# A change to a kernel

A Trainium2 kernel in raw Bass. Each change is traced through the code before it is run; then its result is given, and at the end why.

## The inputs

From the reference program:

~~~python
kernel_name = 'mk_seq_postln_d1_jaxref_r4_7b5d95'
~~~

The reference program's inputs, by name, type and shape:

~~~text
L0_attn_x: float32 [32, 512, 256]
L0_attn_norm1_g: float32 [256]
L0_attn_norm1_b: float32 [256]
L0_attn_in_proj_w: float32 [1024, 256]
L0_attn_conv_w: float32 [512, 1, 4]
L0_attn_conv_b: float32 [512]
L0_attn_x_proj_w: float32 [48, 512]
L0_attn_dt_proj_w: float32 [512, 16]
L0_attn_dt_proj_b: float32 [512]
L0_attn_A_log: float32 [512, 16]
L0_attn_D_param: float32 [512]
L0_attn_out_proj_w: float32 [256, 512]
L0_attn_norm2_g: float32 [256]
L0_attn_norm2_b: float32 [256]
L0_attn_mlp_w1: float32 [512, 256]
L0_attn_mlp_b1: float32 [512]
L0_attn_mlp_w2: float32 [256, 512]
L0_attn_mlp_b2: float32 [256]
L0_ffn_gate_w: float32 [8, 256]
L0_ffn_wg: float32 [8, 128, 256]
L0_ffn_wu: float32 [8, 128, 256]
L0_ffn_wd: float32 [8, 256, 128]
L0_ffn_sg: float32 [128, 256]
L0_ffn_su: float32 [128, 256]
L0_ffn_sd: float32 [256, 128]
~~~

## The kernel

This version passes the check below. Parts that the changes do not touch are left out, as marked.

~~~python
import numpy as np
import concourse.bass as bass
from concourse import mybir
from contextlib import ExitStack
TICKS = 64
def group_sizes(n):
    sizes = []
    for size in (1, 1, 2, 4):
        if n > size:
            sizes.append(size)
            n -= size
    while n:
        sizes.append(min(6, n))
        n -= sizes[-1]
    return sizes[::-1]
AT = {
    "ACT_experts": [125.8349, 126.2786, 128.6914, 129.7322, 133.1345, 133.8168, 136.4565, 138.5684, 141.2255,
        141.2472, 144.8707, 145.174, 146.9989, 148.4336, 152.7768, 154.8916, 157.6147, 160.6303, 161.7127, 162.675,
        167.7438, 168.8768, 173.6123, 175.3521],
    "ACT_finish": [152.1132, 152.6474, 152.6474, 152.8346, 154.7691, 154.7881, 154.9777, 155.2449, 156.499, 156.6221,
        156.6221, 156.6963, 167.925, 168.5433, 169.0152, 169.4621, 169.7055, 169.7055, 170.3904, 170.668, 171.6446,
        171.7721, 173.8009, 174.6068, 192.2694, 194.3961, 194.7513, 196.7923, 197.6055, 199.4175, 199.7463, 200.386,
        201.1541, 201.2197, 201.5376, 201.785],
    "ACT_last": [107.1123, 116.7949, 116.7949, 131.1987, 141.6344, 142.5618, 147.3554, 151.5879],
    "ACT_post": [59.3965, 60.1443, 63.0546, 65.8279, 69.3411, 77.8748, 77.8748, 81.4013, 81.9118, 82.2819, 82.2926,
        82.3115, 82.6169, 83.3936, 83.3936, 83.3936, 84.2319, 85.1166, 86.0537, 87.6693, 87.8289, 89.4347, 90.6136,
        99.1203, 99.394, 99.396, 99.5945, 100.4081, 100.7634, 102.4723, 104.3582, 105.6663, 106.7327, 115.2447],
    "ACT_pre": [-65.1461, -63.1291, -63.1187, -63.1029, -53.689, -53.6722, -49.1052, -48.5693, -36.2662, -32.658,
        -32.658, -32.658, -32.0232, -30.8933, -29.7844, -24.7518, -22.9343, -20.4077, -19.1469, -15.9836, -12.9013,
        -10.9534, -8.0251, -6.698, -4.5746, -2.5485],
    "ACT_results": [127.6933, 127.7841, 130.6684, 131.5627, 136.3698, 136.3805, 139.4378, 140.2409, 142.205, 143.4423,
        146.4957, 146.8542, 150.9572, 151.1166, 156.7845, 157.511, 160.8959, 161.3598, 166.1856, 167.2765, 170.7426,
        171.2678, 188.65, 189.8016],
    "ACT_scan": [1.2711, 2.5095, 3.9792, 4.1104, 6.1659, 7.9768, 9.0613, 9.2763, 9.8665, 9.9742, 10.9098, 11.3361,
        12.7585, 13.2356, 15.356, 16.7908, 17.2465, 18.898, 19.1393, 20.6466, 22.7598, 23.3205, 26.6696, 26.7809,
        26.8144, 27.1105, 27.2571, 27.8078, 29.5388, 29.8702, 30.2959, 31.6193, 31.6526, 32.7694, 32.9673, 33.6968,
        34.1167, 34.3825, 34.7342, 35.6659, 35.8245, 36.9809, 37.3771, 38.7711, 41.0206, 44.1199, 46.0209, 46.0209,
        46.8662, 50.7547, 51.3412, 51.7981, 53.7278, 55.8032, 56.109, 57.0323, 58.957, 59.6344, 59.755, 60.5669,
        62.202, 63.1674, 63.3872, 64.0653],
    "ACT_weigh": [8.9569, 9.9125, 10.7999, 10.9268, 35.4955, 35.7791, 35.9923, 39.2852, 66.5383, 66.579, 66.9556,
        67.0498],
    "DVE_experts": [124.5495, 130.7561, 133.7629, 141.5548, 145.308, 146.862, 149.4881, 153.2142, 159.5503, 164.9631,
        168.4671, 181.8187],
    "DVE_last": [110.3018, 111.6538, 113.4048, 117.2133, 118.8448, 119.1272, 120.0029, 120.2287, 121.1046, 137.9085,
        138.4387, 139.1126, 140.7568, 142.141, 142.2364, 156.7821],
    "DVE_meta": [105.2965, 105.9485, 106.3418, 108.8664],
    "DVE_post": [69.7455, 72.2341, 75.7248, 76.2381, 92.2419, 92.6317, 97.5745, 97.5879, 97.7003, 101.538, 102.0096,
        102.4032, 103.2736, 103.4473, 104.1086, 104.1995, 104.3957, 104.5013, 104.7274, 108.3777],
    "DVE_pre": [-28.5863, -27.7985, -27.2958, -25.513, -24.6503, -24.1816, -22.827, -22.6127, -21.7447, -19.2908,
        -18.8837, -18.7639],
    "DVE_scan": [2.8856, 3.3697, 5.1443, 5.3951, 8.3277, 10.1239, 10.6834, 10.9708, 12.3063, 13.9807, 14.0801,
        16.7071, 17.1097, 18.2015, 18.4984, 18.7528, 19.0812, 20.1004, 20.8863, 22.136, 23.2036, 23.607, 25, 25.1497,
        25.2065, 25.4164, 25.4164, 26.1811, 27.1694, 29.0498, 29.1572, 31.2727, 32.7577, 33.3059, 33.4327, 33.4572,
        34.1568, 36.4151, 36.4525, 37.1139, 37.4361, 37.4765, 37.9421, 42.3549, 47.3854, 47.8169, 48.4412, 49.1299,
        49.1299, 49.2149, 49.423, 49.5395, 50.4135, 50.4135, 50.6227, 51.4109, 52.2595, 52.3407, 57.5707, 57.6261,
        60.4432, 62.0348, 62.5827, 62.6187],
    "DVE_weigh": [14.8469, 16.3681, 17.3528, 18.6505, 18.886, 19.0624, 20.0085, 20.0085, 20.0085, 20.0085, 22.0307,
        22.5914, 23.0648, 24.6111, 24.6133, 24.6415, 25.4541, 25.7795, 26.2836, 26.6503, 29.5978, 31.0644, 31.921,
        33.2365, 33.8074, 34.7355, 34.9997, 36.2414, 37.4553, 42.3511, 42.9031, 46.0946, 46.9423, 47.5385, 48.4386,
# ... lines 60 to 79 left out
        28.0073, 29.2559, 29.3379, 31.3013, 32.0504, 33.3425, 33.7871, 35.515, 36.0286, 36.0958, 36.1561, 36.3942,
        37.7964, 38.0229, 39.6471, 42.843, 45.8825, 46.6202, 46.6525, 46.7521, 47.8315, 48.487, 49.4249, 49.4418,
        51.4789, 53.5166, 53.5166, 54.5727, 55.9704, 57.6698, 57.6698, 58.2826, 58.2826, 58.7045, 59.3651, 60.0929,
        60.8813, 64.7963, 65.3476, 65.9587, 65.9677],
    "POOL_finish": [142.4813, 143.8018, 145.8918, 147.9589, 149.7381, 149.8828, 149.8912, 150.4062, 152.9036,
        155.3642, 156.2143, 156.6337, 157.4517, 160.7397, 162.0057, 162.8836, 162.937, 163.6029, 167.8808, 168.7141,
        182.6585, 184.3464, 186.0575, 188.6853, 189.1587, 195.0384, 195.6057, 197.2903, 204.1521, 205.4386],
    "POOL_post": [84.2144, 85.0196, 94.7805, 104.0407, 104.188, 105.179, 105.2564, 108.9624, 109.0313, 109.5786,
        112.2958, 114.5586],
    "POOL_pre": [-113.8685, -36.7838, -1.4233, 6.2442],
    "POOL_scan": [4.8698, 11.0045, 13.105, 13.105, 13.4985, 13.6958, 14.1761, 17.3363, 18.621, 20.9889, 24.3334,
        24.7571, 24.8867, 26.4704, 27.6871, 27.6998, 27.7724, 27.9392, 28.8263, 30.5892, 31.9724, 33.7873, 37.8974,
        38.9543, 42.7177, 52.023, 52.1201, 53.522, 55.098, 55.4401, 61.1273, 62.5238],
    "SP_B_rows": [-8.4169],
    "SP_B_spread": [-4.5568, -3.7517, 1.4447, 9.2536, 14.2377, 16.1456, 21.0567, 22.3631, 27.192, 28.3401, 35.4268,
        37.4948, 40.3712, 40.4561, 42.2539, 49.0057],
    "SP_behind": [-60.8412, 224, 410],
    "SP_clear": [-60.8312, -58.5583, -55.8551, -50.6302, -41.323, -41.323, -38.9959, -24.0274, -23.8632, -22.6523,
        -14.3152, -11.0408, -1.9789, 74.0528, 77.6396, 80.6374, 83.0428, 84.4844, 105.8878],
# ... lines 99 to 112 left out
        first = min(at, key=lambda x: (x[0], x[1]))
# ... lines 114 to 120 left out
def build(nc, a, out):
    F32, BF16 = mybir.dt.float32, mybir.dt.bfloat16
    ALU = mybir.AluOpType
    ACT = mybir.ActivationFunctionType
    AX = mybir.AxisListType
    P = 128
    NB, T, D = a["x"].shape
    DI = a["conv_w"].shape[1] * P
    NS = a["A_log"].shape[2]
    NK = a["conv_w"].shape[2]
    NE = a["gate_w"].shape[2]
    NTB, KD, CT = T // P, D // P, DI // P
    R = a["dt_proj_w"].shape[0]
    NX = R + 2 * NS
    E0 = 64
    EPS = 1e-5
    HALF = T // 2
    CH, NBB = 1, 4
    NCH = NS // CH
    STEPS = NS * CT
    NX_IN = 3
    NHB = 9
    OPENED, NACC = (0, NS // 2, NS - 1), 3
    NO = len(OPENED)
    ROW = D + 1
    WIDE = KD * 2 * P + D
    groups = group_sizes(NB)
    NG = len(groups)
    first = [sum(groups[:g]) for g in range(NG)]
# ... lines 150 to 152 left out
    NT = max(tiles)
    CAP = max(groups) * T
    ROOM = CAP + P
    ROWS = NE * ROOM + 28 * P
    NKEPT = 16
    OFF = [groups[g - 2] * T + P if g >= NG - 2 else 0 for g in range(NG)]
    before = [g - 4 if g >= NG - 2 else g - 2 for g in range(NG)]
    pairs_to = [sum(tiles[:g + 1]) // 2 for g in range(NG)]
    PERIODS, PAIRS_MAX, FINS_MAX, NR = NB + 3, 12, 3, 3
    pairs_in, fins_in = [[None] * PAIRS_MAX for _ in range(PERIODS)], [[None] * FINS_MAX for _ in range(PERIODS)]
    ended, finished = 0, 0
    for b in range(first[0] + groups[0] - 1, PERIODS):
        g = min(sum(first[g] + groups[g] - 1 <= b for g in range(NG)), NG - 1)
        waiting = pairs_to[g - 1] - ended
        left = max(groups[g] - (b - first[g] + 1), 1)
        take = min(waiting, PAIRS_MAX, -(-waiting // left))
        ready = sum(groups[g] for g in range(NG - 1) if pairs_to[g] <= ended) + (groups[NG - 1] if b >= NB else 0)
        done = min(ready - finished, 1 if b < NB - 9 else 2 if b < NB - 5 else 3)
        for i in range(take):
            pairs_in[b][i * PAIRS_MAX // take] = ended + i
        for i in range(done):
            fins_in[b][i * FINS_MAX // done] = finished + i
        ended, finished = ended + take, finished + done
    group_of_pair = [g for g in range(NG) for _ in range(tiles[g] // 2)]
    ctx = ExitStack()
    with ctx:
        def sb(name, shape, dtype=F32):
            return ctx.enter_context(nc.sbuf_tensor(name, shape, dtype))
        def sem(name):
            return ctx.enter_context(nc.semaphore("s_" + name))
# ... lines 183 to 192 left out
        conv_w = sb("conv_w", [P, CT, NK])
        conv_b = sb("conv_b", [P, CT])
        dt_b = sb("dt_b", [P, CT])
        A = sb("A", [P, CT, NS])
# ... lines 197 to 202 left out
        xc = [sb(f"xc{i}", [P, CT, T]) for i in range(2)]
        dt = [sb(f"dt{i}", [P, CT, T]) for i in range(2)]
        dtx = [sb(f"dtx{i}", [P, CT, T]) for i in range(2)]
# ... lines 206 to 232 left out
        M_DT = 64
# ... lines 234 to 249 left out
        ps = [ctx.enter_context(nc.psum_tensor(f"ps{i}", [P, 512], F32)) for i in range(8)]
# ... lines 251 to 254 left out
        B_scratch = nc.dram_tensor("B_scratch", (NB, NS * T), F32, kind="Internal").ap()
        X_slots = [nc.dram_tensor(f"X_slots{i}", (ROWS, ROW), F32, kind="Internal").ap() for i in range(2)]
        Y_slots = [nc.dram_tensor(f"Y_slots{i}", (ROWS, D), F32, kind="Internal").ap() for i in range(2)]
        zeros = nc.dram_tensor("zeros", (P, 2 * ROW), F32, kind="Internal").ap()
        shared = nc.dram_tensor("shared", (NB, P, NTB * D), F32, kind="Internal").ap()
# ... lines 260 to 266 left out
        def halves(v):
            v = v[:].rearrange("p a d -> p (a d)")
            return [v[:, i * T * CT // 2:i * T * CT // 2 + WIDE] for i in range(2)]
# ... lines 270 to 272 left out
        def to_finish(f):
            if f >= NB - 2:
                return xt[f % NX_IN]
            return acc[f % 2][:, :, 0:D] if f >= NB - 4 else fx
        s_first, s_weights, s_B_out = sem("first"), sem("weights"), sem("B_out")
        s_x_in = [sem(f"x_in{i}") for i in range(NX_IN)]
        s_Y_cleared, s_zeros, s_behind = [sem(f"Y_cleared{i}") for i in range(2)], sem("zeros"), sem("behind")
        s_padded = [sem(f"padded{i}") for i in range(2)]
        s_kept, s_stored = sem("kept"), sem("stored")
        s_scattered, s_fx_in, s_gathered = sem("scattered"), sem("fx_in"), [sem(f"gathered{t}") for t in range(NTB)]
        s_xin, s_Y_out = [[sem(f"{n}{i}") for i in range(NR)] for n in ("xin", "Y_out")]
        s_wx = [sem(f"wx{i}") for i in range(2)]
        s_w_dense, s_combined = sem("w_dense"), sem("combined")
        s_B_in = [sem(f"B_in{i}") for i in range(NBB)]
        s_zeroed, s_consts, s_halved, s_A_exp = sem("zeroed"), sem("consts"), sem("halved"), sem("A_exp")
        s_negated = sem("negated")
        s_few = sem("few")
        s_bn_post, s_mean_post = sem("bn_post"), sem("mean_post")
        s_tap, s_scan, s_weighed = sem("tap"), sem("scan"), sem("weighed")
        s_silu_z, s_gated, s_diag = sem("silu_z"), sem("gated"), sem("diag")
        s_norm_fin, s_rstd_fin = [sem(n + "_fin") for n in ("norm", "rstd")]
        s_norm_mid, s_rstd_mid, s_var_mid = [sem(n + "_mid") for n in ("norm", "rstd", "var")]
        s_total = {k: sem(f"total_{k}") for k in ("pre", "mid", "fin")}
        s_less = {k: sem(f"less_{k}") for k in ("pre", "mid", "fin")}
# ... lines 297 to 302 left out
        s_tap0, s_silu_x, s_dbc, s_C_tok = sem("tap0"), sem("silu_x"), sem("dbc"), sem("C_tok")
# ... lines 304 to 317 left out
        NROUTE, NMETA = 21, 18
# ... lines 319 to 321 left out
        NFIRST = 9
        FIRST_WEIGHTS, ALL_WEIGHTS = 16 * NFIRST, 16 * (len(loads) - NFIRST + 2)
        CONSTS = 8 + (1 + len(bases)) * NE + CAP // P + NT
        CLEARS = ROWS // P // 2
        def per_batch(b, j, n):
            return b * n + j + 1
        def scans(b, n, j):
            return (b * NS + n) * CT + j + 1
        def weighs(b, n, t):
            k = sum(o <= n for o in OPENED)
            if n in OPENED:
                return s_weighed0, (b * NO + k - 1) * NTB + t + 1
            return s_weighed, (b * (NS - NO) + n - k) * NTB + t + 1
        def sums(b, n, t):
            if n == NS - 1:
                return dt[b % 2][:, t, :]
            return acc[(b * 2 + sum(o <= n for o in OPENED) - 1) % NACC][:, t, :]
        def gathers(b):
            return 2 * 16 * (b + 1)
        def stores(p, k):
            return 32 * ((p - k) // NR + 1)
        def bank(b, j):
            return psP if b else (psP, psE, psG[0], psG[1])[j]
        def empty(b, n):
            for _ in range(n):
                yield b
        block = ctx.enter_context(nc.Block())
        @block.sync
        def _(sp):
            def rows(b):
                sp.dma_start(xt[b % NX_IN][:], a["x"][b].rearrange("(t p) d -> p t d", p=P)).then_inc(
                    s_x_in[b % NX_IN], 16)
# ... lines 354 to 362 left out
            def inputs():
                for b in range(1, NB):
                    yield b
                    if b >= NX_IN:
                        sp.wait_ge(s_kept, (b - NX_IN + 1) * 16)
                    rows(b)
            def behind():
                yield 0
                sp.wait_ge(s_consts, CONSTS)
                sp.dma_start(zeros, xin[0][:].rearrange("p a d -> p (a d)")).then_inc(s_zeros, 16)
                for i in range(2):
                    yield 0
                    sp.dma_start(X_slots[i][NE * ROOM:ROWS, :].rearrange("(p a) d -> p a d", p=P), xin[0][:, 0, :].rearrange(
                        "p (o d) -> p o d", o=1).broadcast_to([P, (ROWS - NE * ROOM) // P, ROW])).then_inc(s_behind, 16)
            def clear():
                for i in range(2):
                    rows = Y_slots[i].rearrange("(p n a) d -> p n (a d)", p=P, a=2)
                    for k in range(CLEARS):
                        yield first[i] + groups[i] * k // CLEARS
                        if (i, k) == (0, 0):
                            sp.wait_ge(s_zeros, 16)
                        sp.dma_start(rows[:, k, :], zeros[:, 0:2 * D]).then_inc(s_Y_cleared[i], 16)
            def B_rows():
                for b in range(NB):
                    yield b
                    sp.wait_ge(s_dbc, b + 1)
                    sp.dma_start(B_scratch[b].rearrange("(n t) -> n t", t=T), dbc[R:R + NS, :]).then_inc(s_B_out, 16)
            def B_spread():
                for g in range(NB * NCH):
                    b, ch = divmod(g, NCH)
                    yield b
                    if g >= NBB:
                        sp.wait_ge(s_dBx, (g - NBB + 1) * CH * 2)
                    sp.wait_ge(s_B_out, 16 * (b + 1))
                    sp.dma_start(Bbc[g % NBB][:].rearrange("p n t -> p (n t)"),
                                 B_scratch[b:b + 1, ch * CH * T:(ch + 1) * CH * T].broadcast_to([P, CH * T])).then_inc(
                        s_B_in[g % NBB], 16)
            def pad(g):
                sp.wait_ge(s_meta, (g + 1) * NMETA)
                if g < 2:
                    sp.wait_ge(s_Y_cleared[g], CLEARS * 16)
                    sp.wait_ge(s_zeros, 16)
                    sp.wait_ge(s_behind, 32)
                for e in range(NE):
                    r = sp.value_load(ends[g % 2][0:1, e:e + 1], min_val=0, max_val=ROWS - P)
                    sp.dma_start(X_slots[g % 2][bass.ds(r, P), :], zeros[:, 0:ROW]).then_inc(s_padded[g % 2], 16)
            def all_rows(g):
                sp.wait_ge(s_scattered, (first[g] + groups[g]) * 2 * NTB * 16)
                sp.wait_ge(s_padded[g % 2], (g // 2 + 1) * NE * 16)
            def last():
                for e in range(NE):
                    yield NB - 1
                    if e == 0:
                        sp.wait_ge(s_scan, (NB - 1) * STEPS)
                        sp.wait_ge(s_out_mm, (NB - 1) * 2)
                        sp.wait_ge(s_kept, (NB - 2) * 16)
                    sp.dma_start(w_dense[e], a["experts"][e]).then_inc(s_w_dense, 16)
# ... lines 420 to 442 left out
            def results():
                for b in range(PERIODS):
                    for p in pairs_in[b]:
# ... lines 446 to 452 left out
                        if before[g] >= 0:
                            for t in range(NTB):
                                sp.wait_ge(s_gathered[t], gathers(first[before[g]] + groups[before[g]] - 1))
                        for i in range(2):
                            r = sp.value_load(where[g % 2][0:1, 0, tile + i:tile + i + 1], min_val=0, max_val=ROWS - P)
# ... lines 458 to 479 left out
        def _(pool):
# ... lines 481 to 496 left out
            def normed(k, n, s_var, s_rstd, s_norm, b):
                pool.wait_ge(s_total[k], (n + 1) * NTB)
                pool.tensor_scalar(less[k][:], total[k][:], -1.0 / D, None, ALU.mult).then_inc(s_less[k], 1)
                yield b
                pool.wait_ge(s_squares[k], (n + 1) * NTB)
                if n:
                    pool.wait_ge(s_norm, n * NTB)
                pool.tensor_scalar(ve[k][:], squares[k][:], 1.0 / D, EPS, ALU.mult, ALU.add).then_inc(s_var, 1)
                pool.wait_ge(s_var, n + 1)
                pool.tensor_tensor(rs[k][:], ve[k][:], m_half[:], ALU.pow).then_inc(s_rstd, 1)
                pool.wait_ge(s_rstd, n * 2 + 1)
                pool.tensor_tensor(nb[k][:], less[k][:], rs[k][:], ALU.mult).then_inc(s_rstd, 1)
            def pre():
                for b in range(NB):
                    yield b
                    yield from normed("pre", b, s_var_pre, s_rstd_pre, s_norm_pre, b)
                    for h, j0 in enumerate(range(0, CT, 2)):
                        two = slice(j0, j0 + 2)
                        yield b
                        pool.wait_ge(s_dt_ln, b + 1)
                        pool.wait_ge(s_dt_relu, per_batch(b, j0 + 1, CT))
                        pool.tensor_tensor(dt[b % 2][:, two, :], dt[b % 2][:, two, :],
                                           dtx[b % 2][:, two, :], ALU.add).then_inc(s_dt_sum, 1)
                        pool.wait_ge(s_dt_sum, per_batch(b, h, 2))
                        pool.wait_ge(s_silu_x, b + 1)
                        pool.tensor_tensor(dtx[b % 2][:, two, :], dt[b % 2][:, two, :], xc[b % 2][:, two, :],
                                           ALU.mult).then_inc(s_dtx, 1)
            def scan():
                for u in range(NB * NS * 2):
                    b, n, h = u // (2 * NS), u // 2 % NS, u % 2
                    g = b * NCH + n // CH
                    yield b
                    pool.wait_ge(s_B_in[g % NBB], (g // NBB + 1) * 16)
                    pool.wait_ge(s_dtx, per_batch(b, h, 2))
                    if u >= 3:
                        pool.wait_ge(s_scan, (u - 2) * 2)
                    pool.tensor_tensor(dBx[u % 3][:], dtx[b % 2][:, 2 * h:2 * h + 2, :],
                                       Bbc[g % NBB][:, n % CH:n % CH + 1, :].broadcast_to([P, 2, T]),
                                       ALU.mult).then_inc(s_dBx, 1)
            def post():
                for b in range(NB):
# ... lines 538 to 541 left out
                    if b:
                        pool.wait_ge(s_norm_post, b * NTB)
                    pool.tensor_scalar(ve["post"][:], mv[:, :, 1], EPS, None, ALU.add).then_inc(s_var_post, 1)
                    pool.tensor_scalar(nb["post"][:], mv[:, :, 0], -1.0, None, ALU.mult).then_inc(s_var_post, 1)
                    pool.wait_ge(s_var_post, (b + 1) * 2)
# ... lines 547 to 552 left out
                    for c in range(2):
# ... lines 554 to 557 left out
                        for t in range(NTB):
                            yield b
                            if (c, t) == (0, 0):
                                pool.wait_ge(s_slot, (b + 1) * 2)
                                pool.wait_ge(s_norm_post, (b + 1) * NTB)
                                if before[g] >= 0:
                                    pool.wait_ge(s_yo, pairs_to[before[g]] * 2)
                            if (c, t) == (1, 0):
                                pool.wait_ge(s_second, b + 1)
# ... lines 567 to 570 left out
            def finish():
                for b in range(PERIODS):
                    for f in fins_in[b]:
# ... lines 574 to 577 left out
                        for c in range(2 if f < NB - 1 else 0):
                            for t in range(NTB):
# ... lines 580 to 589 left out
                                pool.indirect_dma_start(
                                    out=to_finish(f)[:, t, :], out_offset=None, in_=Y_slots[g % 2],
                                    in_offset=bass.IndirectOffsetOnAxis(ap=slots[:, f % NKEPT, c, t:t + 1], axis=0),
                                    compute_op=ALU.add).then_inc(s_gathered[t], 16)
                        yield b
                        if f < NB - 1:
# ... lines 596 to 598 left out
                        pool.wait_ge(s_mean_post, (NB + 1) * NTB)
                        pool.tensor_scalar(ve["fin"][:], mv[:, :, 1], EPS, None, ALU.add).then_inc(s_var_last, 1)
                        pool.tensor_scalar(nb["fin"][:], mv[:, :, 0], -1.0, None, ALU.mult).then_inc(s_var_last, 1)
                        pool.wait_ge(s_var_last, 2)
# ... lines 603 to 608 left out
        def _(act):
# ... lines 610 to 612 left out
            def square(k, n, src, b, s_var, spare):
                for t in range(NTB):
                    yield b
                    if t == 0:
                        act.wait_ge(s_less[k], n + 1)
                        if n:
                            act.wait_ge(s_var, n)
                    if k == "fin" and t:
                        act.wait_ge(s_squares[k], n * NTB + t)
                    act.activation(spare(t), src(t), ACT.Square, bias=less[k][:, t:t + 1],
                                   accum_out=squares[k][:, t:t + 1]).then_inc(s_squares[k], 1)
            def pre():
                for b in range(NB):
# ... lines 626 to 643 left out
                    for k in range(KD):
                        yield b
                        if b >= 2:
                            act.wait_ge(s_y_turned, (b - 1) * CT)
                        act.wait_ge(s_xn_turned, per_batch(b, k, KD))
                        act.activation(xn[:, k, :], psP[:], ACT.Identity, scale=norm1[:, 0, k:k + 1],
                                       bias=norm1[:, 1, k:k + 1]).then_inc(s_xnT, 1)
                    for j in range(CT):
                        yield b
                        act.wait_ge(s_in_mm, per_batch(b, j, CT))
                        if b >= 2:
                            act.wait_ge(s_out_mm, (b - 1) * 2)
                        act.activation(c[:, j, :], bank(b, j)[:], ACT.Identity, scale=conv_w[:, j, NK - 1:NK],
                                       bias=conv_b[:, j:j + 1]).then_inc(s_tap0, 1)
                    yield b
                    act.wait_ge(s_tap, (b + 1) * CT * (NK - 1))
                    act.activation(c[:], c[:], ACT.Silu).then_inc(s_silu_x, 1)
                    yield b
                    act.wait_ge(s_x_mm, b + 1)
                    if b:
                        act.wait_ge(s_B_out, 16 * b)
                    act.activation(dbc, psP[0:NX, :], ACT.Copy).then_inc(s_dbc, 1)
                    yield b
                    act.wait_ge(s_C_turned, b + 1)
                    if b >= 2:
                        act.wait_ge(s_weighed, (b - 1) * (NS - NO) * NTB)
                    act.activation(C_tok[s2][:], psP[:, 0:NTB * NS].rearrange("p (t n) -> p t n", n=NS),
                                   ACT.Copy).then_inc(s_C_tok, 1)
                    for j in range(CT):
                        yield b
                        act.wait_ge(s_dt_mm, per_batch(b, j, CT))
                        act.activation(dtx[s2][:, j, :], bank(b, j)[:], ACT.Abs, bias=dt_b[:, j:j + 1]).then_inc(s_dt_abs, 1)
                        if b >= 2:
                            act.wait_ge(s_dtx, (b - 1) * 2)
                        act.activation(dt[s2][:, j, :], bank(b, j)[:], ACT.Relu, bias=dt_b[:, j:j + 1]).then_inc(s_dt_relu, 1)
                    yield b
                    act.wait_ge(s_dt_abs, (b + 1) * CT)
                    act.activation(dtx[s2][:], dtx[s2][:], ACT.Exp, scale=-1.0).then_inc(s_dt_exp, 1)
                    act.wait_ge(s_dt_exp, b + 1)
                    act.activation(dtx[s2][:], dtx[s2][:], ACT.Ln, bias=1.0).then_inc(s_dt_ln, 1)
            def scan():
                for s in range(NB * STEPS):
                    b, n, j = s // STEPS, s // CT % NS, s % CT
                    yield b
                    if s >= 2:
                        act.wait_ge(s_scan, s - 1)
                    act.wait_ge(s_dt_sum, per_batch(b, j // 2, 2))
                    act.activation(psA[s % 2][:], dt[b % 2][:, j, :], ACT.Exp, scale=A[:, j, n:n + 1]).then_inc(s_dA, 1)
            def weigh():
                for b in range(NB):
                    for k, n in enumerate(OPENED):
                        u = b * 2 + k
                        for t in range(NTB):
# ... lines 697 to 702 left out
                            act.activation(sums(b, n, t), psH[w % 2][:], ACT.Copy,
                                           scale=C_tok[b % 2][:, t, n:n + 1]).then_inc(s_weighed0, 1)
            def post():
                for b in range(NB):
                    x = xt[b % NX_IN]
                    for j in range(CT):
                        yield b
                        if (b, j) == (0, 0):
                            act.wait_ge(s_weights, ALL_WEIGHTS)
                        act.wait_ge(s_z_mm, per_batch(b, j, CT))
                        act.activation(post_tmp[:, j, :], psG[j % 2][:], ACT.Copy).then_inc(s_raw_z, 1)
                    yield b
                    act.wait_ge(s_raw_z, (b + 1) * CT)
                    act.activation(post_tmp[:], post_tmp[:], ACT.Silu).then_inc(s_silu_z, 1)
                    for t in range(NTB):
                        yield b
                        if t % 2 == 0:
                            act.wait_ge(s_out_mm, per_batch(b, t // 2, 2))
                        if t == 0 and b:
                            act.wait_ge(s_scattered, b * 2 * NTB * 16)
# ... lines 723 to 787 left out
            def results():
                for b in range(PERIODS):
                    for p in pairs_in[b]:
                        if p is None:
                            yield from empty(b, 2)
                            continue
                        for i in range(2):
                            yield b
                            act.wait_ge(s_down_e, p + 1)
                            act.activation(xin[p % NR][:, i, 0:D], psE[:, i * D:(i + 1) * D], ACT.Copy,
                                           scale=xin[p % NR][:, i, D:ROW]).then_inc(s_yo, 1)
            def last():
                for e in range(NE):
                    yield NB - 1
                    act.wait_ge(s_up_d, e + 1)
                    act.activation(hs[e][:], ps_up[e % 2][0][:], ACT.Tanh, scale=0.5).then_inc(s_tanh_d, 1)
            def finish():
                for b in range(PERIODS):
# ... lines 806 to 834 left out
        def _(pe):
            pe.wait_ge(s_first, FIRST_WEIGHTS)
            pe.wait_ge(s_consts, CONSTS)
            def pre():
                for b in range(NB):
                    xn, c = xnT[b % 2], xc[b % 2]
                    for k in range(KD):
                        yield b
                        pe.wait_ge(s_norm_pre, (b + 1) * NTB)
                        if k:
                            pe.wait_ge(s_xnT, per_batch(b, k - 1, KD))
                        elif b:
                            pe.wait_ge(s_dt_relu, b * CT)
                        for t in range(NTB):
                            i = pe.transpose(psP[:, t * P:(t + 1) * P], tok_pre[b % 2][:, t, k * P:(k + 1) * P],
                                             ident[:])
                        i.then_inc(s_xn_turned, 1)
                    for j in range(CT):
                        yield b
                        pe.wait_ge(s_xnT, (b + 1) * KD)
                        if b and j:
                            pe.wait_ge(s_tap, per_batch(b, j - 1, CT) * (NK - 1))
                        for k in range(KD):
                            i = pe.matmul(bank(b, j)[:], w_in[:, k, j * P:(j + 1) * P], xn[:, k, :], start=(k == 0),
                                          stop=(k == KD - 1))
                            if k == 0:
                                yield b
                        i.then_inc(s_in_mm, 1)
                    yield b
                    pe.wait_ge(s_silu_x, b + 1)
                    for k in range(CT):
# ... lines 866 to 875 left out
                    for j in range(CT):
# ... lines 877 to 879 left out
                        elif b:
                            pe.wait_ge(s_dt_relu, per_batch(b, j - 1, CT))
                        pe.matmul(bank(b, j)[:], w_dt0[:, j * P:(j + 1) * P], dbc0, start=True, stop=True).then_inc(
                            s_dt_mm, 1)
            def turn():
                for w in range(NB * NS * NTB):
                    n, t = divmod(w, NTB)
                    yield w // (NS * NTB)
                    if w >= 2:
                        pe.wait_ge(*weighs((w - 2) // (NS * NTB), (w - 2) // NTB % NS, (w - 2) % NTB))
                    pe.wait_ge(s_scan, n * CT + CT)
                    for j in range(CT):
                        i = pe.transpose(psH[w % 2][:, j * P:(j + 1) * P],
                                         hs[(n * CT + j) % NHB][:, t * P:(t + 1) * P], ident[:])
                    i.then_inc(s_h_turned, 1)
            def post():
                for b in range(NB):
                    x, xn, c = xt[b % NX_IN], xnT[b % 2], xc[b % 2]
                    for j in range(CT):
                        yield b
                        pe.wait_ge(s_xnT, (b + 1) * KD)
                        if j >= 2:
                            pe.wait_ge(s_raw_z, per_batch(b, j - 2, CT))
                        elif b == 0:
                            pe.wait_ge(s_dt_relu, CT)
# ... lines 905 to 912 left out
                    for j in range(CT):
# ... lines 914 to 920 left out
                        if j < 2:
                            pe.wait_ge(s_raw_z, per_batch(b, j + 2, CT))
                        else:
                            pe.wait_ge(s_gated, per_batch(b, j - 2, CT))
# ... lines 925 to 1057 left out
            def results():
                for b in range(PERIODS):
                    for p in pairs_in[b]:
                        if p is None:
                            yield from empty(b, 1)
                            continue
                        yield b
                        pe.wait_ge(s_hidden_e, p + 1)
                        for m in range(2):
                            i = pe.matmul(psE[:, m * D:(m + 1) * D], ge[:, m * P:(m + 1) * P],
                                          wx[p % 2][:, m, KD * 2 * P:WIDE], start=True, stop=True)
                        i.then_inc(s_down_e, 1)
            def last():
                for s in range(NE + 1):
# ... lines 1072 to 1086 left out
                    if s:
                        yield NB - 1
                        pe.wait_ge(s_hidden_d, s)
                        if s == 1:
                            pe.wait_ge(s_yo, pairs_to[NG - 2] * 2)
                        elif s == 2:
                            pe.wait_ge(s_sum, NB * 2)
# ... lines 1094 to 1104 left out
        def _(dve):
# ... lines 1106 to 1113 left out
            dve.wait_ge(s_A_exp, 1)
            dve.tensor_scalar(A[:], A[:], -1.0, None, ALU.mult).then_inc(s_negated, 1)
            dve.wait_ge(s_consts, CONSTS)
            for j in range(CT):
                dve.tensor_scalar(D_diag[:, j, :], ident[:], D_col[:, j:j + 1], None, ALU.mult).then_inc(s_diag, 1)
            def pre():
                for b in range(NB):
                    c = xc[b % 2]
                    for j in range(CT):
                        for s in range(1, NK):
                            yield b
                            if s == 1:
                                dve.wait_ge(s_tap0, per_batch(b, j, CT))
                            else:
                                dve.wait_ge(s_tap, (b * CT + j) * (NK - 1) + s - 1)
                            dve.scalar_tensor_tensor(out=c[:, j, s:], in0=bank(b, j)[:, 0:T - s],
                                                     scalar=conv_w[:, j, NK - 1 - s:NK - s], in1=c[:, j, s:],
                                                     op0=ALU.mult, op1=ALU.add).then_inc(s_tap, 1)
            def scan():
                for s in range(NB * STEPS):
                    yield s // STEPS
                    dve.wait_ge(s_dA, s + 1)
                    dve.wait_ge(s_dBx, s // 2 + 1)
                    if s >= NHB:
                        dve.wait_ge(s_h_turned, ((s - NHB) // CT + 1) * NTB)
                    dve.tensor_tensor_scan(hs[s % NHB][:], psA[s % 2][:], dBx[s // 2 % 3][:, s % 2, :], 0.0,
                                           ALU.mult, ALU.add).then_inc(s_scan, 1)
            def weigh():
                for b in range(NB):
                    for n in range(NS):
                        if n in OPENED:
                            continue
                        for t in range(NTB):
# ... lines 1147 to 1153 left out
                            dve.scalar_tensor_tensor(out=o, in0=psH[w % 2][:], scalar=C_tok[b % 2][:, t, n:n + 1],
                                                     in1=o, op0=ALU.mult, op1=ALU.add).then_inc(s_weighed, 1)
            def norm(b):
                for t in range(NTB):
                    yield b
                    if t % 2 == 0:
                        dve.wait_ge(s_m2_mm, per_batch(b, t // 2, 2))
                    if t == 0 and b:
                        dve.wait_ge(s_norm_post, b * NTB)
                    dve.bn_stats(stats[:, t, :], psG[t // 2][:, t % 2 * D:(t % 2 + 1) * D]).then_inc(s_bn_post, 1)
                yield b
                dve.wait_ge(s_bn_post, (b + 1) * NTB)
                for t in range(NTB):
                    dve.bn_aggr(mv[:, t, :], stats[:, t, :]).then_inc(s_mean_post, 1)
            def hidden(b, q):
                yield b
                if (b, q) == (0, 0):
                    dve.wait_ge(s_weights, ALL_WEIGHTS)
                    dve.tensor_scalar(ws_d, ws_d, 0.5, None, ALU.mult).then_inc(s_halved, 1)
                dve.wait_ge(s_tanh_s, per_batch(b, q, 2))
                dve.scalar_tensor_tensor(out=gs[q], in0=gs[q], scalar=1.0, in1=psG[0][:, 0:HALF], op0=ALU.add,
                                         op1=ALU.mult).then_inc(s_silu_s, 1)
                dve.wait_ge(s_silu_s, per_batch(b, q, 2))
                dve.tensor_tensor(gs[q], gs[q], psG[0][:, HALF:T], ALU.mult).then_inc(s_hidden_s, 1)
            def post():
                def wide(v):
                    return v.rearrange("p (t o) -> p t o", o=1).broadcast_to([P, NTB, NE])
                for b in range(NB):
                    c = xc[b % 2]
                    for j in range(CT):
                        yield b
                        dve.wait_ge(s_y_turned, per_batch(b, j, CT))
                        dve.wait_ge(s_silu_z, b + 1)
                        dve.tensor_tensor(c[:, j, :], psG[j % 2][:], post_tmp[:, j, :], ALU.mult).then_inc(s_gated, 1)
# ... lines 1188 to 1274 left out
            def experts():
                for b in range(PERIODS):
                    for p in pairs_in[b]:
                        if p is None:
                            yield from empty(b, 1)
                            continue
                        yield b
                        dve.wait_ge(s_tanh_e, p + 1)
                        dve.scalar_tensor_tensor(out=ge[:], in0=ge[:], scalar=1.0, in1=psE[:, 0:HALF], op0=ALU.add,
                                                 op1=ALU.mult).then_inc(s_silu_e, 1)
                        dve.wait_ge(s_silu_e, p + 1)
                        dve.tensor_tensor(ge[:], ge[:], psE[:, HALF:T], ALU.mult).then_inc(s_hidden_e, 1)
# ... lines 1287 to 1317 left out
            def meta():
                for g in range(NG - 1):
                    yield from group_tiles(g, first[g] + groups[g] - 1)
            def group_tiles(g, b):
                done, w = g * NMETA, where[g % 2]
                def by_expert(v):
                    return v.rearrange("p (o e) -> p o e", o=1).broadcast_to([1, NT, NE])
# ... lines 1325 to 1363 left out
def lay_out(i):
    def tiles(w):
        k, m = w.shape
        return w.reshape(k // 128, 128, m).transpose(1, 0, 2)
    def cols(v):
        return v.reshape(-1, 128).T
    g = {k: np.asarray(v) for k, v in i.items()}
    L = lambda k: g["L0_attn_" + k]
    E = lambda k: g["L0_ffn_" + k]
# ... lines 1373 to 1384 left out
def kernel(**inputs):
    import concourse.bacc as bacc
    from concourse.bass_utils import run_bass_kernel_spmd
    nc = bacc.Bacc("TRN2", target_bir_lowering=False, num_devices=1)
    arrays, aps = {}, {}
    for name, v in lay_out(inputs).items():
        v = np.ascontiguousarray(v)
        arrays[f"in_{name}"] = v
        aps[name] = nc.dram_tensor(f"in_{name}", v.shape, mybir.dt.from_np(v.dtype), kind="ExternalInput").ap()
    out = nc.dram_tensor("out", aps["x"].shape, mybir.dt.float32, kind="ExternalOutput").ap()
    build(nc, aps, out)
    return run_bass_kernel_spmd(nc, [arrays], core_ids=[0]).results[0]["out"]
~~~

## The check

Each version is built for the chip and then run in the instruction-level simulator with its race detector on. The run must end, and the outputs must be finite and agree with the reference within bounds. A version can fail by a data race, a semaphore race, a deadlock, NaN or inf, wrong values, a read of memory that it has not written, or a refusal by the build. The simulator fills memory that was never written with NaN and refuses most reads of bytes that still belong to an earlier tile.

## Change 1, to the kernel above

~~~diff
--- before.py
+++ after.py
@@ -26,8 +26,8 @@
         82.3115, 82.6169, 83.3936, 83.3936, 83.3936, 84.2319, 85.1166, 86.0537, 87.6693, 87.8289, 89.4347, 90.6136,
         99.1203, 99.394, 99.396, 99.5945, 100.4081, 100.7634, 102.4723, 104.3582, 105.6663, 106.7327, 115.2447],
     "ACT_pre": [-65.1461, -63.1291, -63.1187, -63.1029, -53.689, -53.6722, -49.1052, -48.5693, -36.2662, -32.658,
-        -32.658, -32.658, -32.0232, -30.8933, -29.7844, -24.7518, -22.9343, -20.4077, -19.1469, -15.9836, -12.9013,
-        -10.9534, -8.0251, -6.698, -4.5746, -2.5485],
+        -32.658, -32.658, -32.0232, -30.8933, -29.7844, -29.7844, -24.7518, -24.7518, -22.9343, -22.9343, -20.4077,
+        -20.4077, -19.1469, -15.9836, -12.9013, -10.9534, -8.0251, -6.698, -4.5746, -2.5485],
     "ACT_results": [127.6933, 127.7841, 130.6684, 131.5627, 136.3698, 136.3805, 139.4378, 140.2409, 142.205, 143.4423,
         146.4957, 146.8542, 150.9572, 151.1166, 156.7845, 157.511, 160.8959, 161.3598, 166.1856, 167.2765, 170.7426,
         171.2678, 188.65, 189.8016],
@@ -46,8 +46,7 @@
     "DVE_meta": [105.2965, 105.9485, 106.3418, 108.8664],
     "DVE_post": [69.7455, 72.2341, 75.7248, 76.2381, 92.2419, 92.6317, 97.5745, 97.5879, 97.7003, 101.538, 102.0096,
         102.4032, 103.2736, 103.4473, 104.1086, 104.1995, 104.3957, 104.5013, 104.7274, 108.3777],
-    "DVE_pre": [-28.5863, -27.7985, -27.2958, -25.513, -24.6503, -24.1816, -22.827, -22.6127, -21.7447, -19.2908,
-        -18.8837, -18.7639],
+    "DVE_pre": [-27.7985, -27.2958, -24.6503, -24.1816, -22.6127, -21.7447, -18.8837, -18.7639],
     "DVE_scan": [2.8856, 3.3697, 5.1443, 5.3951, 8.3277, 10.1239, 10.6834, 10.9708, 12.3063, 13.9807, 14.0801,
         16.7071, 17.1097, 18.2015, 18.4984, 18.7528, 19.0812, 20.1004, 20.8863, 22.136, 23.2036, 23.607, 25, 25.1497,
         25.2065, 25.4164, 25.4164, 26.1811, 27.1694, 29.0498, 29.1572, 31.2727, 32.7577, 33.3059, 33.4327, 33.4572,
@@ -86,7 +85,7 @@
         182.6585, 184.3464, 186.0575, 188.6853, 189.1587, 195.0384, 195.6057, 197.2903, 204.1521, 205.4386],
     "POOL_post": [84.2144, 85.0196, 94.7805, 104.0407, 104.188, 105.179, 105.2564, 108.9624, 109.0313, 109.5786,
         112.2958, 114.5586],
-    "POOL_pre": [-113.8685, -36.7838, -1.4233, 6.2442],
+    "POOL_pre": [-113.8685, -36.7838, -23.8816, -18.4639, -1.4233, 6.2442],
     "POOL_scan": [4.8698, 11.0045, 13.105, 13.105, 13.4985, 13.6958, 14.1761, 17.3363, 18.621, 20.9889, 24.3334,
         24.7571, 24.8867, 26.4704, 27.6871, 27.6998, 27.7724, 27.9392, 28.8263, 30.5892, 31.9724, 33.7873, 37.8974,
         38.9543, 42.7177, 52.023, 52.1201, 53.522, 55.098, 55.4401, 61.1273, 62.5238],
@@ -284,6 +283,7 @@
         s_wx = [sem(f"wx{i}") for i in range(2)]
         s_w_dense, s_combined = sem("w_dense"), sem("combined")
         s_B_in = [sem(f"B_in{i}") for i in range(NBB)]
+        s_tap1, s_conv = sem("tap1"), sem("conv")
         s_zeroed, s_consts, s_halved, s_A_exp = sem("zeroed"), sem("consts"), sem("halved"), sem("A_exp")
         s_negated = sem("negated")
         s_few = sem("few")
@@ -510,6 +510,13 @@
                 for b in range(NB):
                     yield b
                     yield from normed("pre", b, s_var_pre, s_rstd_pre, s_norm_pre, b)
+                    c, tap1 = xc[b % 2], dtx[b % 2]
+                    for h, j0 in enumerate(range(0, CT, 2)):
+                        two = slice(j0, j0 + 2)
+                        yield b
+                        pool.wait_ge(s_tap, per_batch(b, j0 + 1, CT) * (NK - 2))
+                        pool.wait_ge(s_tap1, per_batch(b, j0 + 1, CT))
+                        pool.tensor_tensor(c[:, two, 1:], c[:, two, 1:], tap1[:, two, 0:T - 1], ALU.add).then_inc(s_conv, 1)
                     for h, j0 in enumerate(range(0, CT, 2)):
                         two = slice(j0, j0 + 2)
                         yield b
@@ -655,8 +662,11 @@
                             act.wait_ge(s_out_mm, (b - 1) * 2)
                         act.activation(c[:, j, :], bank(b, j)[:], ACT.Identity, scale=conv_w[:, j, NK - 1:NK],
                                        bias=conv_b[:, j:j + 1]).then_inc(s_tap0, 1)
-                    yield b
-                    act.wait_ge(s_tap, (b + 1) * CT * (NK - 1))
+                        yield b
+                        act.activation(dtx[s2][:, j, :], bank(b, j)[:], ACT.Copy,
+                                       scale=conv_w[:, j, NK - 2:NK - 1]).then_inc(s_tap1, 1)
+                    yield b
+                    act.wait_ge(s_conv, (b + 1) * 2)
                     act.activation(c[:], c[:], ACT.Silu).then_inc(s_silu_x, 1)
                     yield b
                     act.wait_ge(s_x_mm, b + 1)
@@ -853,7 +863,8 @@
                         yield b
                         pe.wait_ge(s_xnT, (b + 1) * KD)
                         if b and j:
-                            pe.wait_ge(s_tap, per_batch(b, j - 1, CT) * (NK - 1))
+                            pe.wait_ge(s_tap, per_batch(b, j - 1, CT) * (NK - 2))
+                            pe.wait_ge(s_tap1, per_batch(b, j - 1, CT))
                         for k in range(KD):
                             i = pe.matmul(bank(b, j)[:], w_in[:, k, j * P:(j + 1) * P], xn[:, k, :], start=(k == 0),
                                           stop=(k == KD - 1))
@@ -1120,12 +1131,12 @@
                 for b in range(NB):
                     c = xc[b % 2]
                     for j in range(CT):
-                        for s in range(1, NK):
+                        for s in range(2, NK):
                             yield b
-                            if s == 1:
+                            if s == 2:
                                 dve.wait_ge(s_tap0, per_batch(b, j, CT))
                             else:
-                                dve.wait_ge(s_tap, (b * CT + j) * (NK - 1) + s - 1)
+                                dve.wait_ge(s_tap, (b * CT + j) * (NK - 2) + s - 2)
                             dve.scalar_tensor_tensor(out=c[:, j, s:], in0=bank(b, j)[:, 0:T - s],
                                                      scalar=conv_w[:, j, NK - 1 - s:NK - s], in1=c[:, j, s:],
                                                      op0=ALU.mult, op1=ALU.add).then_inc(s_tap, 1)
~~~

### Trace

1. The diff, hunk by hunk.
 - AT tables: `ACT_pre` grows by four entries, `DVE_pre` goes from 12 to 8, `POOL_pre` from 4 to 6.
 - Semaphores: `s_tap1` and `s_conv` are new.
 - Pool `pre`: two new adds per batch, `xc[b%2] += dtx[b%2]` shifted by one column, incrementing `s_conv`.
 - ACT `pre`: a second read of `bank(b, j)` into `dtx[s2][:, j, :]`, incrementing `s_tap1`; Silu now waits on `s_conv`.
 - PE `pre`: the bank reuse wait becomes `s_tap` with NK-2, plus `s_tap1`.
 - DVE `pre`: taps start at s=2, with counts using NK-2.

2. Table lengths. The twelve old DVE entries with CT=4 give three taps per j, so NK=4. The new DVE loop yields 4*2=8, and the table has 8. Pool yields 1+1+2+2=6, and the table has 6. ACT gains one yield per j; the table rows hold 10+11+9=30, against 26 before. Counting from the end: one for exp, four for dt, one for C, one for dbc, one for Silu at -19.1469, then four equal pairs from -20.4077 back to -29.7844. Each pair is tap0 and tap1 of one j. The tables match the generators.

3. Arithmetic. The removed tap was `c[:, j, 1:] += bank[:, 0:T-1] * conv_w[NK-2]`. ACT now writes `bank * conv_w[:, j, NK-2:NK-1]` over T columns, and Pool adds `tap1[:, two, 0:T-1]` to `c[:, two, 1:]`. Weight and shift agree, and column 0 stays with tap0 only. `two` covers j 0-1, then 2-3. Both Pool inputs and its output are SBUF tensors, so the no-PSUM rule for Pool is kept. Copy with a per-partition scale already appears in `C_tok` weighing.

4. Counts. For b=0, j=0: s=2 waits `s_tap0` >= 1, and s=3 waits `s_tap` >= 0+1. For b=0, j=3: s=3 waits 3*2+1=7. For b=1, j=0: s=3 waits 4*2+1=9, exactly after the ninth tap. Pool for b=0, h=0 waits `s_tap` >= 2*2=4 and `s_tap1` >= 2; for h=1, 8 and 4. For b=1 these are 12 and 6, then 16 and 8. ACT Silu waits `s_conv` >= 2, then 4, and Pool supplies two per batch. For b=1, j=1, PE waits `s_tap` >= 5*2=10 and `s_tap1` >= 5. Each new semaphore has one producing engine, and nothing clears it.

5. Do later writes to `dtx[s2]` overtake the Pool adds? Abs follows Silu on ACT, and Silu waited for both `s_conv` increments, each raised after its read. Abs overwrites only consumed data. `s_silu_x` also follows, so the later dt path cannot meet tap1 values.

6. Does tap1 of batch b overwrite `dtx` that Pool's scan of batch b-2 still reads? For b=2, ACT first executes `act.wait_ge(s_out_mm, (b - 1) * 2)`, that is 2, batch 0's output matmuls. Those matmuls need the finished y, which sums every n, NS-1 included; each of those came through a scan that waited on its `dBx`. The deciding middle of that chain is partly left out, but the same wait must protect `xc`, which is rewritten at the same place. Batches 0 and 1 use fresh `dtx` buffers. Aliases of `dtx` made in left-out lines cannot be judged; the printed `last` waits for the scans of batches up to NB-2 before it loads `w_dense`.

7. Deadlock. Silu at -19.1469 waits on the Pool add at -18.4639, a different queue. What precedes that add on Pool? In the previous batch's clock the add sits at 45.54. Scan item 24 at 42.7177 comes before it and waits for 44 scans. DVE scan 43 is at 42.3549, and its `s_dA` comes from ACT scan 43 at 38.7711, while Silu is at 44.85. No loop arises there. Pool `post` at 109.0313 waits for `s_second`; the last DVE post entry is 108.3777, already ahead of the last tap on DVE, on which Silu depended before. Visible lines show no cycle; `weave`, `post` and `finish` are partly left out.

8. PSUM reuse by PE. For b=1, every j uses psP. PE's in-projection for j=1 waits for both DVE taps and ACT tap1 of j=0, so no write lands under a reader. For b=0 the four banks differ, and later writers of psP follow `s_silu_x`, hence `s_conv`, hence all tap1 reads. Closed for PE against readers.

9. ACT against DVE on one bank. The ACT lines are tap0 with `.then_inc(s_tap0, 1)`, and immediately after it a second activation that reads `bank(b, j)[:]` and increments `s_tap1`. The DVE line for s=2 is `dve.wait_ge(s_tap0, per_batch(b, j, CT))`, followed by a read of `bank(b, j)[:, 0:T - s]`. Take b=1, j=0, bank psP: `s_tap0` reaches 5, which frees DVE. At that moment ACT's next instruction is tap1 on psP, over all 128 partitions. DVE does not wait on `s_tap1`, and tap1 waits on nothing from DVE. Both engines then stream the same bank and the same quadrants.

10. Does anything order these two reads? Pool and PE wait for both, but only afterwards. s=3 waits on DVE's own `s_tap`, so it may overlap tap1 too. Before the change, tap0 was ACT's only read of the bank in this phase and completed before the DVE taps; the `s_tap0` wait kept the engines apart. The Trainium skill's PSUM page says two engines on one bank and quadrant at once collide, ScalarE read with VectorE read included, and that colliding reads mostly return wrong data. For b=0, j=0 the same overlap occurs on psP, at the first tap of the run.

11. Weighing. Values, counts, SBUF hazards and queue order close on the printed lines. The unordered ACT tap1 read and DVE s=2 read of `bank(b, j)` do not, and they recur for every b and j from (0, 0). Were the detector to regard two reads as harmless, nothing else visible would fail. The forecast is a PSUM bank conflict between ACT and DVE, with real uncertainty over whether read against read is reported.

Verdict before the run: it fails with a data race (chance of passing: 43 in 100).

### Result

The version failed with a data race.

~~~text
PsumBankConflict: PSUM bank conflict (core 0): DVE READ(ps4) and the earlier Activation READ(ps4) both use PSUM bank 4, partitions 0-31, and nothing orders them: the earlier instruction is Activation instruction #17 and engine DVE is only synchronized with Activation instructions through #16.
Prior Instruction I-24241 : ACT Activation out=[dt.float32@dtx0_set:[[2048, 128], [1, 512]]] in=[dt.float32@ps4_set:[[512, 128], [1, 512]], 0, dt.float32@conv_w_set+2:[[16, 128], [1, 1]], 0] func=ActivationFunctionType.Copy  update:S[s_tap1]++1
Current Instruction I-61422 : DVE TensorScalarPtr wait:S[s_tap0]>=1 out=[dt.float32@xc0_set+2:[[2048, 128], [1, 510]]] in=[dt.float32@ps4_set:[[512, 128], [1, 510]], dt.float32@conv_w_set+1:[[16, 128], [1, 1]], dt.float32@xc0_set+2:[[2048, 128], [1, 510]]] op0=AluOpType.mult reverse0=False op1=AluOpType.add reverse1=False apply_transpose=False is_tensor_scalar_addr=False is_scalar_tensor_tensor=True is_tensor_tensor_scan=False negate_second_output=False  update:S[s_tap]++1
~~~

## Trying a fix

Step 9 found it: Activation #17 is tap1 on `ps4`, raising `s_tap1`; the DVE tap waits only for `s_tap0` >= 1, raised by #16. A repair can order the `s == 2` tap behind tap1. A wait on `s_tap1` there does so for every batch and `j`.

~~~diff
--- before.py
+++ after.py
@@ -1136,4 +1136,5 @@
                             if s == 2:
                                 dve.wait_ge(s_tap0, per_batch(b, j, CT))
+                                dve.wait_ge(s_tap1, per_batch(b, j, CT))
                             else:
                                 dve.wait_ge(s_tap, (b * CT + j) * (NK - 2) + s - 2)
~~~

Tap1 number b*CT+j+1 now ends before the first DVE tap on that bank, and the `s == 3` tap follows by `s_tap`. PE already holds the next write of psP behind both readers. Tap1 follows tap0 in ACT's queue and waits for nothing from DVE's taps, so no cycle arises. The remaining risk is another use of `dtx` or of a bank in left-out lines that the first fault hid; passing is likely. Chance of passing: 88 in 100.

The patched version passed the check.

The pass confirms that one wait on `s_tap1` before the `s == 2` tap closes the reported conflict, and that nothing hidden behind it fails the check; on a chip the patched version was not run. It cures the fault. It gives up only the overlap of tap1 with the DVE tap on the same bank. ACT's second read and Pool's add remain, and the printed lines show no other place to mend.

## Why change 1 failed

The deciding rule is that two engines on one bank and quadrant need an order even when both only read. The check enforces it and the Trainium skill's PSUM page states it. Before the change, `s_tap0` was enough, because tap0 was ACT's only read of the bank in this phase.

A chip would be harmed too. `s_tap0` releases DVE just as ACT's own second read becomes due, and that page measures a ScalarE read with a VectorE read raising `PSUM_COLLISION`, with mostly wrong data for the readers. This kernel on a chip: not run.

The trace in hindsight. The forecast was right, by the right cause. Step 9 decided it, and step 10 placed the first overlap at b=0, j=0, where the message has it. The recount agrees: 30, 8 and 6 table entries, Pool waits on `s_tap` of 4, 8, 12 and 16, `s_tap0` at 5 for b=1, j=0, and 44 scans for Pool item 24. The result settles the doubt in step 11: the checker does report a read against a read. Step 6 rested on a partly left-out chain behind `s_out_mm`, and step 7 on left-out parts of `weave`, `post` and `finish`; the failing run stopped too early to test either. The patched version keeps ACT's tap1 writes to `dtx` and Silu's wait on the Pool adds, and it ran to the end with no race and no deadlock, which bears out the conclusions of both steps, though not each link behind them.

To carry over. When a change adds a second read of a PSUM bank on one engine, check that every other engine's access to that bank and quadrant is ordered against the later read as well, since a semaphore raised by the first read does not cover it and read against read also conflicts.
